# A change to a kernel

A Trainium2 kernel in raw Bass. Each change is traced through the code before it is run; then its result is given, and at the end why.

## The inputs

From the reference program:

~~~python
kernel_name = 'mk_decoder_preln_d1_seqx_r4_38fb36'
~~~

The reference program's inputs, by name, type and shape:

~~~text
x: float32 [8, 256, 256]
ctx_1024: float32 [8, 256, 256]
L0_attn_WA: float32 [256, 256]
L0_attn_WB: float32 [256, 256]
L0_attn_WAf: float32 [256, 256]
L0_attn_WBf: float32 [256, 256]
L0_attn_w1: float32 [1, 256]
L0_attn_w2: float32 [1, 256]
L0_attn_b: float32 [1]
L0_attn_Wc: float32 [1, 256]
L0_xattn_Wq: float32 [256, 256]
L0_xattn_Wk: float32 [256, 256]
L0_xattn_Wv: float32 [256, 256]
L0_ffn_norm_scale: float32 [256]
L0_ffn_w_router: float32 [8, 256]
L0_ffn_w_up: float32 [8, 1408, 256]
L0_ffn_w_down: float32 [8, 256, 704]
~~~

## The kernel

This version passes the check below. Parts that the changes do not touch are left out, as marked.

~~~python
import concourse.bass as bass
from concourse import mybir
from contextlib import ExitStack
P = 128
NBATCH = 8
SEQ = 256
D = 256
NT = NBATCH * SEQ // P
NE = 8
H = 704
HA = 512
HB = H - HA
# ... lines 13 to 20 left out
NSLOT = 2 * NT + NE - 1
# ... lines 22 to 27 left out
def const_layout():
    out = []
    for names in ((("ident", P), ("ones", P), ("last", P), ("edge", 2), ("mhalf", NT), ("minus", NT)),
                  (("mask", 384), ("qcos", SEQ), ("qsin", 2 * SEQ), ("kcos", SEQ), ("ksin", 2 * SEQ)),
                  (("before", P), ("key", NT * NE), ("restart", P), ("steps", P), ("tileno", 40 * NE),
                   ("column", P), ("starts", NSLOT), ("tokno", 2 * NT), ("padrow", 1))):
        at, cols = {}, 0
# ... lines 35 to 39 left out
def build(nc, x, ctxT, wproj, wproj2, w1, w2, gbias, wq, wk, wv, nscale, wr, wup, wdn, consts, consts_b, consts2, xrow_hbm, out):
    fp32, fp16, bf16, i32 = mybir.dt.float32, mybir.dt.float16, mybir.dt.bfloat16, mybir.dt.int32
    ALU, ACT, AX = mybir.AluOpType, mybir.ActivationFunctionType, mybir.AxisListType
    ds = bass.ds
    (at_const, n_const), (at_const_b, n_const_b), (at_route, n_route) = const_layout()
    ctx = ExitStack()
    with ctx:
        def sb(name, shape, dt=fp32):
            return ctx.enter_context(nc.sbuf_tensor(name, shape, dt))
        def sem(name):
            return ctx.enter_context(nc.semaphore(name))
# ... lines 51 to 53 left out
        up_w = expert_w[:, 0:NE * UPC].bitcast(fp16)
        dn_raw = expert_w[:, DN0 + DN_SHIFT:DN0 + DN_SHIFT + (NE - 1) * DNC]
        dn_w = expert_w[:, DN0:DN0 + NE * DNC].bitcast(fp16)
# ... lines 57 to 62 left out
        cst_b = sb("cst_b", [P, n_const_b])
        front = sb("front", [P, 2 * W1 + 3 * 512 + 2 + 2 * NE + 1])
        ident16 = sb("ident16", [P, P], fp16)
        small = sb("small", [P, 64 + 4 * NT + 22 + 88])
        take_idx = sb("take_idx", [P, NSLOT], i32)
        add_idx = sb("add_idx", [P, NSLOT], i32)
        dn_small = sb("dn_small", [P, 6 * NE])
        arena = sb("arena", [P, 8104])
        def view(base, lo, *shape):
            n = 1
            for s in shape:
                n *= s
            v = base[:, lo:lo + n]
            if len(shape) == 2:
                v = v.rearrange("p (a b) -> p a b", a=shape[0])
            if len(shape) == 3:
                v = v.rearrange("p (a b c) -> p a b c", a=shape[0], b=shape[1])
            return v
        def const(name):
            if name in at_const:
                lo, hi = at_const[name]
                return cst[:, lo:hi]
            lo, hi = at_const_b[name]
            return cst_b[:, lo:hi]
        ident = const("ident")
# ... lines 88 to 98 left out
        def route(name):
            lo, hi = at_route[name]
            return cst2[:, lo:hi]
# ... lines 102 to 141 left out
        kr = view(arena, 1024, 2, 2, SEQ)
        qr = view(arena, 2048, 2, 2, SEQ)
        vt = view(arena, 3072, 2, 2, D)
        retT = view(arena, 4096, 384)
        xn = view(arena, 4480, 2, D)
        xnT = view(arena, 5504, 2, SEQ)
        xrow_f = view(front, 0, 2 * D)
        xrow = xrow_f[:, :].bitcast(fp16).rearrange("p (j n) -> p j n", j=2)
        assert 5504 + 512 <= o and 4112 + 2 * W1 + H <= 5332 and o + 2048 <= 8104
        sc = sb("sc", [P, NT, NE])
        def rt(n):
# ... lines 153 to 165 stand in the diff
        tilef = view(arena, o + 3 * NE, 40)
        cmpt = view(arena, o + 3 * NE + 40, 40 * NE)
        o += 3 * NE + 40 + 40 * NE
        in_tile = view(arena, o, NT * NSLOT).bitcast(fp16).rearrange("p (a n) -> p a n", n=NSLOT)
        o += NT * NSLOT
# ... lines 171 to 177 stand in the diff
        xs = view(arena, 0, 2 * XROW).bitcast(fp16).rearrange("p (s n) -> p s n", s=2)
        xsT = view(arena, 1120, 2, 2 * P).bitcast(fp16).rearrange("p s (c n) -> p s c n", c=4)
        sg = view(arena, 1728, H)
        hh = view(arena, 2432, H)
        hT = view(arena, 3136, H).bitcast(fp16).rearrange("p (c n) -> p c n", c=NHS)
        yt = view(arena, 3904, 2, D)
        hs = view(arena, 4416, H).bitcast(fp16)
        hs_high, hs_low_tail, hs_low4, hs_low = hs[:, 0:H], hs[:, H:H + HLAST], hs[:, H + HLAST:H + HLAST + P], hs[:, 2 * H - HA:2 * H]
        pair_scale = view(arena, 5120, NSLOT)
        bank = [ctx.enter_context(nc.psum_tensor(f"bank{i}", [P, 512], fp32)) for i in range(8)]
        s_cst = sem("constants_loaded")
# ... lines 189 to 200 left out
        s_cst2 = sem("routing_constants_loaded")
# ... lines 202 to 216 left out
        s_u2, s_tr2, s_u2T = sem("u2_ready"), sem("u2_transposed"), sem("u2T_ready")
        s_K, s_Q, s_V = sem("k_ready"), sem("q_ready"), sem("v_ready")
        s_rk, s_rq = sem("k_bank_read"), sem("q_bank_read")
        s_kr, s_qr = sem("k_rotated"), sem("q_rotated")
        s_vt = sem("v_copied")
        s_R, s_ret = sem("scores_ready"), sem("retention_ready")
        s_O, s_x2 = sem("retained_ready"), sem("x2_ready")
        s_st3, s_mv3, s_ve3, s_r34 = sem("sums3_ready"), sem("mean_var3_ready"), sem("var_eps3_ready"), sem("scales3_ready")
        s_pp = sem("pool_step")
        s_x2s, s_out0 = sem("x2_plus_skip_ready"), sem("skip_stored")
        s_xh, s_xl, s_xn = sem("xn_high_ready"), sem("xn_low_ready"), sem("xn_ready")
# ... lines 228 to 233 stand in the diff
        s_probs, s_ps = sem("probabilities_stored"), sem("pair_scale_ready")
        s_mark, s_col32, s_tab = sem("pair_marks_ready"), sem("pair_columns_ready"), sem("slot_table_summed")
        s_take = sem("slot_table_ready")
        s_xs = [sem("slot_rows_loaded_0"), sem("slot_rows_loaded_1")]
        s_xsT = [sem("slot_rows_transposed_0"), sem("slot_rows_transposed_1")]
        s_up = sem("up_part_ready")
        s_sg, s_h = sem("silu_ready"), sem("h_part_ready")
        s_hhi, s_hlo = sem("h_high_ready"), sem("h_low_ready")
        s_trh, s_hTa, s_hTb = sem("h_transposed"), sem("hT_first_bank_ready"), sem("hT_second_bank_ready")
        s_y, s_yt = sem("y_ready"), sem("y_copied")
        s_add = sem("y_added")
        spare = sb("spare", [P, 2])
        hT_bank = [bank[4][:, :].bitcast(fp16).rearrange("p (c n) -> p c n", n=P),
                   bank[5][:, 0:3 * P // 2].bitcast(fp16).rearrange("p (c n) -> p c n", n=P)]
        block = ctx.enter_context(nc.Block())
        def at(it, k, d):
            off = k - d
            return (it * 2 + off if off else it * 2), (it + off // 2 if off // 2 else it), off % 2
# ... lines 252 to 263 left out
                    step(it, 1, lo + 1)
            for t in range(hi, n):
                step(t // 2, t % 2, t)
        def raw_chunk(n):
            return up_raw[:, ds(n * 2 * H, 2 * H)]
        def split_source(n):
            if isinstance(n, int) and n >= 2 * NE - 2:
                return up_late[:, (n - 2 * NE + 2) * 2 * H:(n - 2 * NE + 3) * 2 * H]
            return raw_chunk(n)
        def part(n, low):
            return up_w[:, ds(n * UPC + low * 2 * H, 2 * H)]
# ... lines 275 to 285 stand in the diff
        B_STEPS = (NBATCH + 4, 4, 8)
        E_STEPS = (NSLOT + 3, 6, 38)
        SPLIT_E_STEPS = (NSLOT + 3, 14, 38)
        def dn_part(m, low):
            at_m = m * DNC + (DNH if low else 0)
            return dn_w[:, at_m:at_m + DNH]
        def dn_raw_part(m):
            if m >= 2 * NE - 2:
                return dn_late[:, (m - 2 * NE + 2) * DNH:(m - 2 * NE + 3) * DNH]
            return dn_raw[:, m * DNH:(m + 1) * DNH]
        def dn_at(w0, c, low):
            at_c = (c // 3) * DNC + (DNH if low else 0) + (c % 3) * D
            return dn_w[:, ds(w0 + at_c, D)]
        @block.sync
        def _(sp):
# ... lines 301 to 316 left out
            def load_ctx(b, slot):
                sp.dma_start(cT[:, slot], ctxT[ds(b, 1)].rearrange("o (c p) n -> p (o c) n", p=P)).then_inc(s_c[slot], 16)
# ... lines 319 to 322 left out
            sp.dma_start(cst_b[:, :], consts_b).then_inc(s_cstb, 16)
# ... lines 324 to 333 left out
            def step_b(it, k, r):
# ... lines 335 to 347 left out
                if r == NBATCH:
                    sp.wait_ge(s_V, NBATCH)
                    sp.dma_start(cst2, consts2).then_inc(s_cst2, 16)
                    load_down(NE - 1, dn_late, s_dn_late)
                if live(r, 3, NBATCH):
                    b, _, _ = at(it, k, 3)
                    sp.wait_ge(s_xl, b + 1)
                    sp.dma_start(xrow_hbm[ds(b * SEQ, SEQ), 0:D].rearrange("(j p) n -> p j n", p=P),
                                 xrow_f[:, :].rearrange("p (j n) -> p j n", j=2)).then_inc(s_row, 16)
                    sp.wait_ge(s_x2s, b + 1)
                    sp.dma_start(out[ds(b * SEQ, SEQ), :].rearrange("(j p) n -> p j n", p=P), rows[:, ds(b * 2, 2), :]).then_inc(s_out0, 16)
# ... lines 359 to 369 left out
        def _(act):
            act.wait_ge(s_cst, 16)
            nc.scalar.activation(ident16[:, :], ident, ACT.Copy).then_inc(s_sc, 1)
            def square(it, k, r, c):
                if live(r, 2, NE):
# ... lines 375 to 379 left out
                    nc.scalar.activation(squares, raw_chunk(e * 2 + c), ACT.Square, scale=ns_s[:, c:c + 1],
                                         accum_out=sq[:, ds(e * 2 + c, 1)]).then_inc(s_sq, 1)
            def step_a(it, k, r):
                if r == 2:
                    act.wait_ge(s_fw, 96)
                if live(r, 1, NBATCH):
# ... lines 386 to 391 left out
                    for j in range(2):
                        last = nc.scalar.activation(ut[:, 2 * slot + j, 0:D], rows[:, ds(b * 2 + j, 1), :].squeeze(1), ACT.Identity,
# ... lines 394 to 396 left out
                if live(r, 1, NBATCH):
# ... lines 398 to 401 left out
                    nc.scalar.activation(uT[:, 2 * slot:2 * slot + 2, 1:SEQ],
                                         bank[slot][:, :].rearrange("p (c n) -> p c n", c=2)[:, :, 1:SEQ],
                                         ACT.Copy).then_inc(s_uT, 1)
# ... lines 405 to 414 left out
            def high_parts(chunks):
                for n in chunks:
# ... lines 417 to 422 left out
                    nc.scalar.activation(part(n, 0), split_source(n), ACT.Copy, scale=up_scale[:, ds(n, 1)]).then_inc(s_hi, 1)
# ... lines 424 to 433 left out
            def down_high(first, last):
                for m in range(first, last):
                    if m == 0:
                        act.wait_ge(s_dscl, 2)
                        act.wait_ge(s_sqd, NE)
                    if m >= 2:
                        act.wait_ge(s_dlo, m - 1)
                    if m == 2 * NE - 2:
                        act.wait_ge(s_dn_late, 48)
                    nc.scalar.activation(dn_part(m, 0), dn_raw_part(m), ACT.Copy,
                                         scale=dn_scale[:, m // 2:m // 2 + 1]).then_inc(s_dhi, 1)
            def xn_high(b):
# ... lines 446 to 451 stand in the diff
                if 4 <= r <= NBATCH:
                    down_square(r - 1)
                if live(r, 0, NBATCH):
                    b, _, _ = at(it, k, 0)
                    act.wait_ge(s_nb2, b + 1)
                    if r >= 1:
                        act.wait_ge(s_tr2, b)
                    for j in range(2):
                        last = nc.scalar.activation(u2[:, j], rows[:, ds(b * 2 + j, 1), :].squeeze(1), ACT.Identity,
                                                    bias=nb2[:, ds(b * 2 + j, 1)], scale=rstd2[:, ds(b * 2 + j, 1)])
                    last.then_inc(s_u2, 1)
                if live(r, 1, NBATCH):
# ... lines 464 to 467 left out
                    if r >= 3:
                        act.wait_ge(s_O, b - 1)
                    nc.scalar.activation(vt[:, slot], bank[4][:, :].rearrange("p (c n) -> p c n", c=2),
                                         ACT.Copy).then_inc(s_vt, 1)
                if live(r, 0, NBATCH):
# ... lines 473 to 475 left out
                        act.wait_ge(s_Q, b)
                    nc.scalar.activation(u2T, bank[0][:, :].rearrange("p (c n) -> p c n", c=2),
                                         ACT.Copy).then_inc(s_u2T, 1)
                if r in (2, 3):
                    high_parts(split_chunks(it, k, r))
                if live(r, 3, NBATCH):
                    b, _, slot = at(it, k, 3)
                    act.wait_ge(s_tr3, b + 1)
                    if r >= 4:
                        act.wait_ge(s_rtr, b)
                    nc.scalar.activation(xnT, bank[1][:, :].rearrange("p (c n) -> p c n", c=2),
# ... lines 487 to 492 stand in the diff
                        row = rows[:, ds(b * 2 + j, 1), :].squeeze(1)
                        last = nc.scalar.activation(row, row, ACT.Identity, bias=nb3[:, slot, j:j + 1],
                                                    scale=ve3[:, slot, 0, j:j + 1])
                    last.then_inc(s_x2s, 1)
                if r == 1:
                    high_parts(split_chunks(it, k, r))
# ... lines 499 to 523 stand in the diff
            def step_e(it, k, r):
                if live(r, 1, NSLOT):
                    i, _, _ = at(it, k, 1)
                    e = act.snap(act.value_load(tile_e[0:1, ds(i, 1)], min_val=0, max_val=NE - 1))
                if live(r, 3, NSLOT):
                    i, _, slot = at(it, k, 3)
                    act.wait_ge(s_y, i + 1)
                    act.wait_ge(s_ps, i + 1)
                    if r >= 5:
                        act.wait_ge(s_add, 16 * i - 16)
                    nc.scalar.activation(yt[:, slot], bank[7][:, 0:D], ACT.Copy, scale=pair_scale[:, ds(i, 1)]).then_inc(s_yt, 1)
                if live(r, 1, NSLOT):
# ... lines 536 to 539 left out
                    nc.scalar.activation(sg[:, 0:HA], bank[0][:, 0:HA], ACT.Silu, scale=descale[:, ds(e, 1)]).then_inc(s_sg, 1)
                if live(r, 2, NSLOT):
# ... lines 542 to 545 left out
                    nc.scalar.activation(hT[:, 8:NHS], hT_bank[1], ACT.Copy).then_inc(s_hTb, 1)
                if r in UP_SLOT:
                    high_parts([UP_SLOT[r]])
                for m in DN_SLOT.get(r, []):
                    down_high(m, m + 1)
                if live(r, 1, NSLOT):
# ... lines 552 to 555 left out
                    nc.scalar.activation(hs_high[:, 0:HA], hh[:, 0:HA], ACT.Copy).then_inc(s_hhi, 1)
# ... lines 557 to 559 left out
                    nc.scalar.activation(sg[:, HA:H], bank[2][:, 0:HB], ACT.Silu, scale=descale2[:, ds(e, 1)]).then_inc(s_sg, 1)
                    act.wait_ge(s_h, 2 * i + 2)
                    nc.scalar.activation(hs_high[:, HA:H], hh[:, HA:H], ACT.Copy).then_inc(s_hhi, 1)
            steps(act, step_e, *SPLIT_E_STEPS)
        @block.gpsimd
        def _(pool):
# ... lines 566 to 571 left out
            mhalf, minus = const("mhalf"), const("minus")
            def step_a(it, k, r):
# ... lines 574 to 583 left out
                if live(r, 1, NBATCH):
# ... lines 585 to 587 left out
                    nc.gpsimd.tensor_tensor(rows[:, ds(b * 2, 2), :], rows[:, ds(b * 2, 2), :], ut[:, 2 * slot:2 * slot + 2, 0:D],
                                            ALU.add).then_inc(s_xu, 1)
# ... lines 590 to 600 left out
            def step_b(it, k, r):
# ... lines 602 to 604 left out
                if live(r, 1, NBATCH):
                    b, _, slot = at(it, k, 1)
                    for n, (bank_read, rotated, dst) in enumerate(((s_rk, s_kr, kr), (s_rq, s_qr, qr))):
# ... lines 608 to 610 left out
                        nc.gpsimd.tensor_tensor(dst[:, slot], dst[:, slot], rot[:, n], ALU.add).then_inc(rotated, 1)
# ... lines 612 to 615 left out
                if live(r, 2, NBATCH):
# ... lines 617 to 621 left out
                    nc.gpsimd.tensor_tensor(ve3[:, slot, 0], r34[:, slot, 0], const("ones")[:, 0:2], ALU.add)
# ... lines 623 to 626 left out
            pool.wait_ge(s_rd, TILE_LINKS)
            nc.gpsimd.tensor_tensor(marks, in_tile, route("tokno").unsqueeze(2).broadcast_to([P, 2 * NT, NSLOT]),
                                    ALU.mult).then_inc(s_mark, 1)
            pool.wait_ge(s_out0, 16 * NBATCH)
            pool.wait_ge(s_pad, 16)
            pool.wait_ge(s_row, 16 * NBATCH)
            pool.wait_ge(s_probs, 16)
            pool.wait_ge(s_take, 1)
            def take(i):
                if i >= 2:
                    pool.wait_ge(s_xsT[i % 2], 16 * (i // 2))
                    pool.wait_ge(s_ps, i - 1)
                pool.indirect_dma_start(out=xs_row[:, i % 2], out_offset=None, in_=xrow_hbm,
# ... lines 640 to 645 stand in the diff
                    pool.wait_ge(s_add, 16 * i)
                pool.indirect_dma_start(out=out, in_=yt[:, i % 2], in_offset=None,
                                        out_offset=bass.IndirectOffsetOnAxis(ap=add_idx[:, i:i + 1], axis=0),
                                        compute_op=ALU.add).then_inc(s_add, 16)
                if i + 4 < NSLOT:
                    take(i + 4)
            pool.wait_ge(s_add, 16 * NSLOT)
        @block.vector
        def _(dve):
            V = nc.vector
            V.memset(spare[:, 0:1], 0.0)
            dve.wait_ge(s_cst, 16)
            V.memset(wb_s[:, :, D + 1], 0.0)
            V.memset(wbf_s[:, :, D + 1], 0.0)
            def step_a(it, k, r):
                if live(r, 0, NBATCH):
# ... lines 662 to 667 left out
                    for j in range(2):
                        last = V.bn_stats(st6[:, j], rows[:, ds(b * 2 + j, 1), :].squeeze(1))
# ... lines 670 to 675 left out
                    V.tensor_scalar(ve1[:, slot], mv1[:, slot, :, 1], 1e-5, None, ALU.add).then_inc(s_ve, 1)
                if r == 0:
                    dve.wait_ge(s_fw, 96)
                    for n, (w, ww) in enumerate(((wb_s, w1_s), (wbf_s, w2_s))):
                        for c in range(2):
                            last = V.tensor_tensor_reduce(out=bank[6 + n][:, c * D:(c + 1) * D], in0=w[:, c, 0:D], in1=ww,
                                                          scale=1.0, scalar=0.0, op0=ALU.mult, op1=ALU.add, accum_out=w[:, c, D:D + 1])
                    last.then_inc(s_col, 1)
                    dve.wait_ge(s_col, 1)
                    for c in range(2):
                        diagonal = wb_s[:, c, c * P:(c + 1) * P]
                        V.tensor_tensor(diagonal, diagonal, ident, ALU.subtract).then_inc(s_col, 1)
                    for j, (ww, we) in enumerate(((w1_s, w1_edge), (w2_s, w2_edge))):
                        V.tensor_scalar(we, ww, const("edge")[:, j:j + 1], None, ALU.mult).then_inc(s_col, 1)
                if live(r, 3, NBATCH):
# ... lines 691 to 693 left out
                    for j in range(2):
                        last = V.scalar_tensor_tensor(out=rows[:, ds(b * 2 + j, 1), :].squeeze(1),
                                                      in0=bank[2 + 2 * slot + j][:, 0:D], scalar=gam[:, slot, j:j + 1],
                                                      in1=rows[:, ds(b * 2 + j, 1), :].squeeze(1), op0=ALU.mult, op1=ALU.add)
                    last.then_inc(s_x1, 1)
                    wait_apart(dve, (s_x1, b + 1))
                    for j in range(2):
                        last = V.bn_stats(st6[:, 2 + j], rows[:, ds(b * 2 + j, 1), :].squeeze(1))
# ... lines 702 to 707 left out
                    V.tensor_scalar(mean2[:, ds(b * 2, 2)], mv2[:, :, 0], 0.0, None, ALU.add)
                    V.tensor_scalar(ve2[:, ds(b * 2, 2)], mv2[:, :, 1], 1e-5, None, ALU.add).then_inc(s_ve2, 1)
                if live(r, 1, NBATCH):
# ... lines 711 to 716 left out
                    for j, ww in enumerate((w1_edge, w2_edge)):
                        last = V.tensor_tensor_reduce(out=bank[6 + j][:, 0:D], in0=ut[:, 2 * slot + j, 0:D], in1=ww, scale=1.0, scalar=0.0,
                                                      op0=ALU.mult, op1=ALU.add, accum_out=edge_logit[:, slot, j:j + 1])
                    last.then_inc(s_uw, 1)
                    dve.wait_ge(s_uw, b + 1)
                    V.tensor_scalar(gate_bias[:, slot], edge_logit[:, slot], gb_s, None, ALU.add).then_inc(s_gb, 1)
            steps(dve, step_a, *A_STEPS)
            dve.wait_ge(s_fro, 1)
            V.tensor_reduce(fro, bank[1][:, 0:2 * NE].rearrange("p (e c) -> p e c", c=2), AX.X, ALU.add).then_inc(s_scl, 1)
# ... lines 726 to 731 left out
            def low_parts(chunks):
                for n in chunks:
                    dve.wait_ge(s_hi, n + 1)
                    if not isinstance(n, int) or n > 0:
                        dve.wait_ge(s_lo, n)
                    V.scalar_tensor_tensor(out=part(n, 1), in0=split_source(n), scalar=up_scale[:, ds(n, 1)],
                                           in1=part(n, 0), op0=ALU.mult, op1=ALU.subtract).then_inc(s_lo, 1)
            def down_low(first, last):
                for m in range(first, last):
                    dve.wait_ge(s_dhi, m + 1)
                    if m:
# ... lines 743 to 748 stand in the diff
                    V.tensor_scalar(dfro, bank[3][:, 0:NE], 1e-37, None, ALU.max).then_inc(s_dscl, 1)
                if live(r, 2, NBATCH):
                    b, _, slot = at(it, k, 2)
                    dve.wait_ge(s_R, b + 1)
                    if r >= 3:
                        dve.wait_ge(s_O, b)
                    V.tensor_tensor(retT, bank[5][:, 0:384], const("mask"), ALU.mult).then_inc(s_ret, 1)
                if live(r, 1, NBATCH):
                    b, _, slot = at(it, k, 1)
                    for n, (ready, rotated, read, used, dst, cos, sin) in enumerate((
                            (s_K, s_kr, s_rk, s_R, kr, const("kcos"), const("ksin")),
                            (s_Q, s_qr, s_rq, s_R, qr, const("qcos"), const("qsin")))):
# ... lines 761 to 766 left out
                        V.tensor_tensor(dst[:, slot], src, cos.unsqueeze(1).broadcast_to([P, 2, SEQ]), ALU.mult)
                        for m in range(2):
                            last = V.tensor_tensor(rot[:, n, m], src[:, 1 - m], sin[:, m * SEQ:(m + 1) * SEQ], ALU.mult)
# ... lines 770 to 779 left out
                    V.reciprocal(descale, descale).then_inc(s_scl, 1)
                if live(r, 3, NBATCH):
                    b, _, slot = at(it, k, 3)
                    dve.wait_ge(s_pp, 2 * b + 1)
                    if r >= 4:
                        dve.wait_ge(s_tr3, b)
                        dve.wait_ge(s_xl, b)
                    for j in range(2):
                        last = V.tensor_scalar(xn[:, j], rows[:, ds(b * 2 + j, 1), :].squeeze(1), mv3[:, slot, j, 0:1],
                                               r34[:, slot, 1, j:j + 1], ALU.subtract, ALU.mult)
                    last.then_inc(s_xn, 1)
# ... lines 791 to 796 stand in the diff
                    dve.wait_ge(s_O, b + 1)
                    V.tensor_tensor(rows[:, ds(b * 2, 2), :], bank[6][:, :].rearrange("p (j n) -> p j n", j=2),
                                    rows[:, ds(b * 2, 2), :], ALU.add).then_inc(s_x2, 1)
                    wait_apart(dve, (s_x2, b + 1))
                    for j in range(2):
                        last = V.bn_stats(st6[:, 2 + j], rows[:, ds(b * 2 + j, 1), :].squeeze(1))
                    last.then_inc(s_st3, 1)
                    wait_apart(dve, (s_st3, b + 1))
                    for j in range(2):
                        last = V.bn_aggr(mv3[:, slot, j], st6[:, 2 + j])
                    last.then_inc(s_mv3, 1)
                    dve.wait_ge(s_mv3, b + 1)
                    V.tensor_scalar(ve3[:, slot, 0], mv3[:, slot, :, 1], 1e-5, None, ALU.add)
                    V.tensor_scalar(ve3[:, slot, 1], mv3[:, slot, :, 1], XN_VAR, XN_EPS, ALU.mult, ALU.add).then_inc(s_ve3, 1)
                if r in (2, 3, NBATCH + 1):
                    low_parts(split_chunks(it, k, r))
            steps(dve, step_b, *B_STEPS)
            done = [0]
            def link(ins):
                done[0] += 1
                ins.then_inc(s_rd, 1)
# ... lines 818 to 829 stand in the diff
            link(V.scalar_tensor_tensor(out=key1, in0=dsc, scalar=0.0, in1=key, op0=ALU.is_ge, op1=ALU.mult))
            link(V.tensor_reduce(km1, key1, AX.X, ALU.max))
            link(V.tensor_tensor(hot[:, 0], key1, wide(km1), ALU.is_equal))
            link(V.scalar_tensor_tensor(out=s2, in0=hot[:, 0], scalar=-1e30, in1=dsc, op0=ALU.mult, op1=ALU.add))
            link(V.tensor_reduce(m2, s2, AX.X, ALU.max))
            link(V.tensor_tensor(key2, s2, wide(m2), ALU.is_equal))
            link(V.tensor_tensor(key2, key2, key, ALU.mult))
            link(V.tensor_reduce(km2, key2, AX.X, ALU.max))
            link(V.tensor_tensor(hot[:, 1], key2, wide(km2), ALU.is_equal))
            both_ej, cum_ej, excl_ej = (v.rearrange("p (e j) -> p j e", e=NE) for v in (both, cum, excl))
            link(V.tensor_tensor(both_ej, hot[:, 0], hot[:, 1], ALU.add))
            link(V.tensor_tensor_scan(cum, route("restart"), both, 0.0, ALU.mult, ALU.add))
            link(V.tensor_tensor(excl, cum, both, ALU.subtract))
            assert done[0] == MARK_LINKS, done[0]
            dve.wait_ge(s_ex, 1)
# ... lines 845 to 851 stand in the diff
                                 route("steps").rearrange("p (e j) -> p e j", e=NE), ALU.is_gt))
            link(V.tensor_reduce(ntile[:, 1:NE + 1], pick[:, 0:P].rearrange("p (e j) -> p e j", e=NE), AX.X, ALU.add))
            first_slot = route("tileno")[:, 0:NE * NE].rearrange("p (i e) -> p e i", e=NE)[:, 0]
            link(V.tensor_tensor_scan(base, ntile[:, 0:NE], first_slot, 0.0, ALU.add, ALU.max))
            link(V.scalar_tensor_tensor(out=pos.rearrange("p (j e) -> p j e", j=NT), in0=base.unsqueeze(1).broadcast_to([P, NT, NE]),
                                        scalar=float(P), in1=bank[0][:, 0:P].rearrange("p (e j) -> p j e", e=NE),
                                        op0=ALU.mult, op1=ALU.add))
            link(V.tensor_tensor(pick.rearrange("p (n a) -> p n a", n=2), hot.rearrange("p n j e -> p n (j e)"),
                                 pos.unsqueeze(1).broadcast_to([P, 2, P]), ALU.mult))
            link(V.tensor_reduce(posf, pick.rearrange("p (n e) -> p n e", e=NE), AX.X, ALU.add))
            link(V.tensor_copy(posi, posf))
            link(V.tensor_scalar(posi, posi, P - 1, None, ALU.bitwise_and))
            link(V.tensor_copy(slot_col, posi))
            link(V.tensor_tensor(slot_tile, posf, slot_col, ALU.subtract))
            link(V.tensor_tensor(in_tile, slot_tile.unsqueeze(2).broadcast_to([P, 2 * NT, NSLOT]),
                                 starts.unsqueeze(1).broadcast_to([P, 2 * NT, NSLOT]), ALU.is_equal))
# ... lines 868 to 881 stand in the diff
            link(V.tensor_tensor(cmpt[0:1].rearrange("p (i e) -> p i e", e=NE),
                                 base[0:1].unsqueeze(1).broadcast_to([1, 40, NE]),
                                 route("tileno")[0:1].rearrange("p (i e) -> p i e", e=NE), ALU.is_le))
            link(V.tensor_reduce(tilef[0:1], cmpt[0:1].rearrange("p (i e) -> p i e", e=NE), AX.X, ALU.add))
            V.tensor_scalar(tile_e[:, :], tilef[0:1], -1.0, None, ALU.add).then_inc(s_te, 1)
            dve.wait_ge(s_te, 1)
            V.scalar_tensor_tensor(out=y_scale, in0=inv_fro, scalar=256.0, in1=inv_fro, op0=ALU.mult, op1=ALU.mult).then_inc(s_ysc, 1)
            dve.wait_ge(s_ysc, 1)
            V.tensor_tensor(y_scale, y_scale, dn_scale, ALU.mult).then_inc(s_ysc, 1)
# ... lines 891 to 898 stand in the diff
                    i, _, _ = at(it, k, 1)
                    e_h = dve.snap(dve.value_load(tile_e[0:1, ds(i, 1)], min_val=0, max_val=NE - 1))
                if live(r, 0, NSLOT):
                    i, _, _ = at(it, k, 0)
                    e_pair = dve.snap(dve.value_load(tile_e[0:1, ds(i, 1)], min_val=0, max_val=NE - 1))
                if live(r, 2, NSLOT):
                    i, _, _ = at(it, k, 2)
                    dve.wait_ge(s_trh, i + 1)
                    if r >= 3:
                        dve.wait_ge(s_y, i)
                    V.tensor_copy(hT[:, 0:8], hT_bank[0]).then_inc(s_hTa, 1)
                if live(r, 0, NSLOT):
                    i, half, slot = at(it, k, 0)
                    dve.wait_ge(s_xs[slot], 16 * half + 16)
                    V.tensor_tensor(pair_scale[:, ds(i, 1)], xs_row[:, slot, ds(e_pair + D, 1)], y_scale[:, ds(e_pair, 1)],
                                    ALU.mult).then_inc(s_ps, 1)
                if live(r, 1, NSLOT):
                    i, _, _ = at(it, k, 1)
                    for q, (src, cols) in enumerate(((bank[1][:, 0:HA], slice(0, HA)), (bank[2][:, HB:2 * HB], slice(HA, H)))):
# ... lines 918 to 921 left out
                        V.scalar_tensor_tensor(out=hh[:, cols], in0=src, scalar=h_scale[:, ds(e_h, 1)], in1=sg[:, cols],
# ... lines 923 to 931 left out
                    if r in UP_SLOT:
                        low_parts([UP_SLOT[r]])
                    for m in DN_SLOT.get(r, []):
                        down_low(m, m + 1)
            steps(dve, step_e, *SPLIT_E_STEPS)
        @block.tensor
        def _(pe):
            T = nc.tensor
            def transposes(dst, src):
                for c in range(2):
                    for j in range(2):
                        last = T.transpose(dst[:, c * SEQ + j * P:c * SEQ + (j + 1) * P], src(j, c), ident)
                return last
            pe.wait_ge(s_cst, 16)
            def project(slot, j):
                dst = bank[2 + 2 * slot + j][:, 0:W1]
                for c in range(2):
                    T.matmul(dst, uT[:, 2 * slot + c, j * P:(j + 1) * P], wb_s[:, c], start=c == 0, stop=False)
                for c in range(2):
                    last = T.matmul(dst, uT[:, 2 * slot + c, j * P + 1:(j + 1) * P + 1], wbf_s[:, c], start=False,
                                    stop=c == 1 and j == 0)
                if j == 1:
                    last = T.matmul(dst[:, 0:D], const("last"), ut[:, 2 * slot + j, 0:D], start=False, stop=True)
# ... lines 955 to 976 left out
            T.matmul(bank[1][:, 0:2 * NE], const("ones"), sq, start=True, stop=True).then_inc(s_fro, 1)
            def keys(slot):
                for m in range(2):
                    for c in range(2):
                        last = T.matmul(bank[2][:, m * SEQ:(m + 1) * SEQ], wk_s[:, c, m * P:(m + 1) * P], cT[:, slot, c],
                                        start=c == 0, stop=c == 1)
                last.then_inc(s_K, 1)
            def scores(it, k, r):
# ... lines 985 to 989 left out
                for m in range(2):
                    T.matmul(bank[5][:, 0:SEQ], kr[:, slot, m, 0:P], qr[:, slot, m, :], start=m == 0, stop=m == 1)
                for m in range(2):
                    last = T.matmul(bank[5][:, SEQ:SEQ + P], kr[:, slot, m, P:SEQ], qr[:, slot, m, P:SEQ],
                                    start=m == 0, stop=m == 1)
                last.then_inc(s_R, 1)
            def step_b(it, k, r):
                if live(r, 2, NBATCH) and r > 3:
                    scores(it, k, r)
                if live(r, 4, NBATCH):
# ... lines 1000 to 1003 left out
                    pe.wait_ge(s_sc, b + 1)
                    for j in range(2):
                        for c in range(2):
                            last = T.matmul(bank[7][:, j * NE:(j + 1) * NE], xnT[:, c, j * P:(j + 1) * P], wr_s[:, c],
                                            start=c == 0, stop=c == 1)
                    last.then_inc(s_rtr, 1)
# ... lines 1010 to 1014 left out
                if live(r, 1, NBATCH):
# ... lines 1016 to 1023 left out
                    for m in range(2):
                        for c in range(2):
                            last = T.matmul(bank[3][:, m * SEQ:(m + 1) * SEQ], wq_s[:, c, m * P:(m + 1) * P], u2T[:, c],
# ... lines 1027 to 1032 left out
                    for j in range(2):
                        for c in range(2):
                            last = T.matmul(bank[4][:, j * D:(j + 1) * D], cT[:, slot, c, j * P:(j + 1) * P], wv_s[:, c],
# ... lines 1036 to 1045 left out
                if live(r, 2, NBATCH):
# ... lines 1047 to 1051 left out
                    T.matmul(bank[6][:, 0:D], retT[:, 0:P], vt[:, slot, 0], start=True, stop=True)
                    T.matmul(bank[6][:, D:2 * D], retT[:, P:SEQ], vt[:, slot, 0], start=True, stop=False)
                    T.matmul(bank[6][:, D:2 * D], retT[:, SEQ:SEQ + P], vt[:, slot, 1], start=False, stop=True).then_inc(s_O, 1)
                if live(r, 3, NBATCH):
                    b, _, _ = at(it, k, 3)
                    if r == 3:
                        pe.wait_ge(s_scl, 1)
                    pe.wait_ge(s_xn, b + 1)
                    if r >= 4:
                        pe.wait_ge(s_xnT, b)
                    transposes(bank[1], lambda j, c: xn[:, j, c * P:(c + 1) * P]).then_inc(s_tr3, 1)
                if r == NBATCH:
                    pe.wait_ge(s_sqd, NE)
# ... lines 1065 to 1080 stand in the diff
            expert = {}
            def load_expert(name, i, scale):
                e = pe.value_load(tile_e[0:1, ds(i, 1)], min_val=0, max_val=NE - 1)
                expert[name + "_ready"] = pe.snap(e * 2 + 2)
                expert[name] = pe.snap(e * scale)
            def up(i, slot, w0, q, lo, n, between=None):
                for m, (c, a, w) in enumerate(products):
                    if m == 3 and between:
                        between()
                    last = T.matmul(bank[q][:, 0:n], xsT[:, slot, 2 * a + c],
                                    up_w[:, ds(w0 + c * UPC + w * 2 * H + lo, n)],
                                    start=m == 0, stop=m == len(products) - 1)
                last.then_inc(s_up, 1)
            def step_e(it, k, r):
# ... lines 1095 to 1106 left out
                if live(r, 2, NSLOT):
# ... lines 1108 to 1113 left out
                    for c in range(NHS):
                        last = T.transpose(hT_bank[c // 8][:, c % 8], hs[:, c * P:(c + 1) * P], ident16[:, :])
# ... lines 1116 to 1124 left out
                if live(r, 2, NSLOT):
# ... lines 1126 to 1135 left out
                    for c in range(NH - 1):
                        if c == 2 and k == 0 and 4 <= r < NSLOT:
                            load_expert("up", at(it, k, 0)[0], 2 * UPC)
                        T.matmul(y, hT[:, c], dn_at(w_dn, c, 0), start=c == 0, stop=False)
                        T.matmul(y, hT[:, c], dn_at(w_dn, c, 1), start=False, stop=False)
                        T.matmul(y, hT[:, NH if c == NH - 2 else NH + 1 + c], dn_at(w_dn, c, 0), start=False, stop=False)
                    T.matmul(y, hT[:, NH - 1], dn_at(w_dn, NH - 1, 0), start=False, stop=False)
                    T.matmul(y, hT[:, NH - 1], dn_at(w_dn, NH - 1, 1), start=False, stop=True).then_inc(s_y, 1)
            steps(pe, step_e, *E_STEPS)
def constants():
# ... lines 1146 to 1152 left out
    put(a, at1, "ident", np.eye(P))
# ... lines 1154 to 1168 left out
    put(b, at2, "before", p[:, None] < p[None])
    put(a, at1, "ones", 1.0)
# ... lines 1171 to 1174 left out
    put(b, at2, "column", np.arange(P)[None])
# ... lines 1176 to 1179 left out
def kernel(**inputs):
# ... lines 1181 to 1191 left out
    cst, cst_b, cst2 = constants()
    value, gate = v["L0_ffn_w_up"][:, :H], v["L0_ffn_w_up"][:, H:]
    w_up = np.concatenate([gate[:, :HA], value[:, :HA], gate[:, HA:], value[:, HA:]], 1)
    arrays = {
        "x": v["x"],
        "ctxT": np.ascontiguousarray(v["ctx_1024"].transpose(0, 2, 1)),
        "wproj": chunks(v["L0_attn_WB"].T),
        "wproj2": chunks(v["L0_attn_WBf"].T),
# ... lines 1200 to 1202 left out
        "wq": chunks(evens_first(v["L0_xattn_Wq"].T)),
        "wk": chunks(evens_first(v["L0_xattn_Wk"].T)),
        "wv": chunks(v["L0_xattn_Wv"].T),
        "nscale": np.ascontiguousarray(v["L0_ffn_norm_scale"].reshape(2, P).T),
        "wr": chunks(v["L0_ffn_w_router"].T),
# ... lines 1208 to 1211 left out
        "consts_b": cst_b,
# ... lines 1213 to 1221 left out
~~~

## The check

Each version is built for the chip and then run in the instruction-level simulator with its race detector on. The run must end, and the outputs must be finite and agree with the reference within bounds. A version can fail by a data race, a semaphore race, a deadlock, NaN or inf, wrong values, a read of memory that it has not written, or a refusal by the build. The simulator fills memory that was never written with NaN and refuses most reads of bytes that still belong to an earlier tile.

## Change 1, to the kernel above

~~~diff
--- before.py
+++ after.py
@@ -153,13 +153,15 @@
             return view(arena, 128 * n, NT, NE)
         dsc, key1, s2, key2, ex = (rt(n) for n in range(5))
         hot = view(arena, 128 * 5, 2, P).rearrange("p n (j e) -> p n j e", e=NE)
-        both, cum, excl, pos = (view(arena, 128 * n, P) for n in range(7, 11))
+        both, cum, excl = (view(arena, 128 * n, P // 2).bitcast(fp16) for n in range(7, 10))
+        pos = view(arena, 128 * 10, P)
         pick = view(arena, 128 * 11, 2 * P)
+        before16, ones16 = (view(arena, 128 * 13 + 64 * n, P // 2).bitcast(fp16) for n in range(2))
         vec = 128 * 14
         m1, km1, m2, km2, esum, rsum = (view(arena, vec + NT * n, NT) for n in range(6))
         posf = view(arena, vec + 8 * NT, 2 * NT)
-        slot_col, slot_tile = (view(arena, vec + n * NT, NT).bitcast(fp16) for n in (10, 11))
-        posi = view(arena, vec + 18 * NT, 2 * NT).bitcast(i32)
+        posi, slot_col = view(arena, vec + 18 * NT, 2 * NT).bitcast(i32), view(arena, vec + 6 * NT, 2 * NT)
+        slot_tile = view(arena, vec + 10 * NT, NT).bitcast(fp16)
         column, starts = view(arena, vec + 12 * NT, 64).bitcast(fp16), view(arena, vec + 16 * NT, 20).bitcast(fp16)[:, 0:NSLOT]
         o = vec + 20 * NT
         ntile, base = view(arena, o, NE + 1), view(arena, o + 2 * NE, NE)
@@ -171,7 +173,7 @@
         marks = view(arena, o, NT * NSLOT).bitcast(fp16).rearrange("p (a n) -> p a n", n=NSLOT)
         o += NT * NSLOT
         in_col = view(arena, o, NT * P).bitcast(fp16).rearrange("p (a n) -> p a n", n=P)
-        empty = view(arena, 0, NSLOT)
+        empty = view(arena, 7700, NSLOT)
         assert o + NT * P <= 8104
         tile_e = view(arena, 5840, 40).bitcast(i32)[0:1]
         xs_row = view(arena, 0, 2, XROW)
@@ -228,6 +230,7 @@
         s_tr3, s_xnT = sem("xn_transposed"), sem("xnT_ready")
         s_rtr, s_sc = sem("router_ready"), sem("router_scores_copied")
         s_rd = sem("routing_step")
+        s_rc = sem("routing_constants_copied")
         s_ex = sem("exponents_ready")
         s_cnt = sem("counts_ready")
         s_prob, s_te = sem("probabilities_ready"), sem("tile_experts_ready")
@@ -275,11 +278,10 @@
         def split_chunks(it, k, r):
             return [at(it, k, 1)[0]] if live(r, 1, 2 * FRONT) else []
         FRONT = 4
-        MARK_LINKS, TILE_LINKS = 16, 29
-        DN_DRAIN, DN_COUNT = 4, 7
-        UP_GATHER, DN_GATHER = 2 * FRONT + 2, 2 * FRONT + 2
-        UP_SLOT = {1: 10, 3: 11, 4: 12, 6: 13, 9: 14, 11: 15}
-        DN_SLOT = {2: [10], 5: [11], 7: [12, 13], 10: [14], 12: [15]}
+        MARK_LINKS, TILE_LINKS = 14, 27
+        DN_DRAIN, UP_GATHER = 2, 2 * FRONT + 1
+        UP_SLOT = {1: 9, 2: 10, 3: 11, 5: 12, 6: 13, 9: 14, 11: 15}
+        DN_SLOT = {1: [8], 3: [9], 4: [10], 6: [11], 7: [12, 13], 10: [14], 12: [15]}
         DN_ORDER = (1, 2, NE - 1, 0, 3, 4, 5, 6)
         XN_VAR, XN_EPS = (1.0 + 1e-6) / XSCALE ** 2, 1e-5 * 1e-6 / XSCALE ** 2
         A_STEPS = (NBATCH + 3, 4, 8)
@@ -446,6 +448,12 @@
                 if not isinstance(b, int) or b > 0:
                     act.wait_ge(s_row, 16 * b)
                 nc.scalar.activation(xrow[:, :, 0:D], xn, ACT.Copy).then_inc(s_xh, 1)
+            def router_scores(it, k, r):
+                b, _, _ = at(it, k, 4)
+                act.wait_ge(s_rtr, b + 1)
+                nc.scalar.activation(sc[:, ds(b * 2, 2), :],
+                                     bank[7][:, 0:2 * NE].rearrange("p (j e) -> p j e", j=2),
+                                     ACT.Copy).then_inc(s_sc, 1)
             def step_b(it, k, r):
                 if 4 <= r <= NBATCH + 1:
                     high_parts(split_chunks(it, k, r))
@@ -487,6 +495,8 @@
                                          ACT.Copy).then_inc(s_xnT, 1)
                     if r < NBATCH + 2:
                         xn_high(b)
+                    if r == NBATCH + 2:
+                        router_scores(it, k, r)
                     act.wait_ge(s_r34, b + 1)
                     act.wait_ge(s_xn, b + 1)
                     for j in range(2):
@@ -499,25 +509,18 @@
                 if 1 <= r <= 3:
                     down_square(r - 1)
                 if live(r, 4, NBATCH):
-                    b, _, _ = at(it, k, 4)
-                    act.wait_ge(s_rtr, b + 1)
-                    nc.scalar.activation(sc[:, ds(b * 2, 2), :],
-                                         bank[7][:, 0:2 * NE].rearrange("p (j e) -> p j e", j=2),
-                                         ACT.Copy).then_inc(s_sc, 1)
+                    if r != NBATCH + 2:
+                        router_scores(it, k, r)
                     if r == NBATCH + 1:
-                        down_high(0, 2)
-                    if r == NBATCH + 2:
-                        down_high(2, DN_DRAIN)
+                        down_high(0, DN_DRAIN)
                     if r == NBATCH + 3:
-                        xn_high(b)
+                        xn_high(NBATCH - 1)
             steps(act, step_b, B_STEPS[0], B_STEPS[0], B_STEPS[0])
-            down_high(DN_DRAIN, DN_DRAIN + 1)
-            act.wait_ge(s_rd, 4)
+            act.wait_ge(s_rd, 2)
             nc.scalar.activation(ex, dsc, ACT.Exp).then_inc(s_ex, 1)
             nc.scalar.activation(spare[:, 1:2], const("mhalf")[:, 0:1], ACT.Silu)
-            down_high(DN_DRAIN + 1, 2 * FRONT)
+            down_high(DN_DRAIN, 2 * FRONT)
             high_parts(range(2 * FRONT, UP_GATHER))
-            down_high(2 * FRONT, DN_GATHER)
             act.wait_ge(s_te, 1)
             act.wait_ge(s_scl, 6)
             act.wait_ge(s_ysc, 4)
@@ -640,6 +643,7 @@
                                         in_offset=bass.IndirectOffsetOnAxis(ap=take_idx[:, i:i + 1], axis=0)).then_inc(s_xs[i % 2], 16)
             for i in range(4):
                 take(i)
+            pool.wait_ge(s_take, 2)
             for i in range(NSLOT):
                 pool.wait_ge(s_yt, i + 1)
                 if i:
@@ -743,6 +747,14 @@
                         dve.wait_ge(s_dlo, m)
                     V.scalar_tensor_tensor(out=dn_part(m, 1), in0=dn_raw_part(m), scalar=dn_scale[:, m // 2:m // 2 + 1],
                                            in1=dn_part(m, 0), op0=ALU.mult, op1=ALU.subtract).then_inc(s_dlo, 1)
+            def routing_constants():
+                dve.wait_ge(s_cst2, 16)
+                dve.wait_ge(s_O, NBATCH)
+                V.tensor_copy(column, route("column")).then_inc(s_rc, 1)
+                V.tensor_copy(starts, route("starts")).then_inc(s_rc, 1)
+                V.memset(ntile[:, 0:1], 0.0).then_inc(s_rc, 1)
+                V.tensor_copy(before16, route("before")).then_inc(s_rc, 1)
+                V.tensor_copy(ones16, const("ones")).then_inc(s_rc, 1)
             def step_b(it, k, r):
                 if r == NBATCH + 1:
                     dve.wait_ge(s_dfro, 1)
@@ -791,6 +803,7 @@
                 if r == 1 or 4 <= r <= NBATCH:
                     low_parts(split_chunks(it, k, r))
                 if r == NBATCH + 2:
+                    routing_constants()
                     down_low(0, DN_DRAIN)
                 if live(r, 2, NBATCH):
                     b, _, slot = at(it, k, 2)
@@ -818,12 +831,8 @@
                 dve.wait_ge(s_rd, done[0])
             def wide(v):
                 return v.unsqueeze(2).broadcast_to([P, NT, NE])
-            dve.wait_ge(s_cst2, 16)
-            dve.wait_ge(s_O, NBATCH)
-            link(V.tensor_copy(column, route("column")))
-            link(V.tensor_copy(starts, route("starts")))
-            V.memset(ntile[:, 0:1], 0.0)
             key = route("key").rearrange("p (j e) -> p j e", j=NT)
+            dve.wait_ge(s_rc, 5)
             dve.wait_ge(s_sc, NBATCH + 1)
             link(V.tensor_reduce(m1, sc[:, :, :], AX.X, ALU.max))
             link(V.tensor_tensor(dsc, sc[:, :, :], wide(m1), ALU.subtract))
@@ -845,7 +854,6 @@
             link(V.tensor_reduce(esum, ex, AX.X, ALU.add))
             link(V.reciprocal(rsum, esum))
             V.tensor_tensor(ex, ex, wide(rsum), ALU.mult).then_inc(s_prob, 1)
-            down_low(DN_DRAIN, DN_COUNT)
             dve.wait_ge(s_cnt, 1)
             link(V.tensor_tensor(pick[:, 0:P].rearrange("p (e j) -> p e j", e=NE),
                                  bank[1][:, 0:NE].unsqueeze(2).broadcast_to([P, NE, NT]),
@@ -868,14 +876,11 @@
             assert done[0] == TILE_LINKS, done[0]
             dve.wait_ge(s_xl, NBATCH)
             dve.wait_ge(s_rtr, NBATCH)
-            for n in range(4):
-                part_n = slice(8 * n, 8 * n + 8)
-                V.tensor_tensor(in_col[:, part_n], slot_col[:, part_n].unsqueeze(2).broadcast_to([P, 8, P]),
-                                column.unsqueeze(1).broadcast_to([P, 8, P]), ALU.is_equal).then_inc(s_col32, 1)
-            down_low(DN_COUNT, 2 * FRONT)
+            for n in range(2 * NT):
+                V.tensor_scalar(in_col[:, n], column, slot_col[:, n:n + 1], None, ALU.is_equal).then_inc(s_col32, 1)
             table = bank[2][:, 0:NSLOT]
             dve.wait_ge(s_tab, 1)
-            V.tensor_scalar(take_idx[:, :], table, -1.0, 0.0, ALU.add, ALU.max)
+            V.tensor_scalar(take_idx[:, :], table, -1.0, 0.0, ALU.add, ALU.max).then_inc(s_take, 1)
             link(V.tensor_scalar(empty, table, 0.0, route("padrow"), ALU.is_equal, ALU.mult))
             V.scalar_tensor_tensor(out=add_idx[:, :], in0=table, scalar=-1.0, in1=empty,
                                    op0=ALU.add, op1=ALU.add).then_inc(s_take, 1)
@@ -891,8 +896,8 @@
             dve.wait_ge(s_ysc, 2)
             V.reciprocal(y_scale, y_scale).then_inc(s_ysc, 1)
             V.tensor_copy(descale2, descale).then_inc(s_ysc, 1)
+            down_low(DN_DRAIN, 2 * FRONT)
             low_parts(range(2 * FRONT, UP_GATHER))
-            down_low(2 * FRONT, DN_GATHER)
             dve.wait_ge(s_ysc, 4)
             def step_e(it, k, r):
                 if live(r, 1, NSLOT):
@@ -1065,16 +1070,19 @@
                     pe.wait_ge(s_rq, NBATCH)
                     T.matmul(bank[3][:, 0:NE], const("ones"), sqd, start=True, stop=True).then_inc(s_dfro, 1)
             steps(pe, step_b, *B_STEPS)
+            pe.wait_ge(s_rc, 5)
             pe.wait_ge(s_rd, MARK_LINKS)
-            T.matmul(bank[1][:, 0:NE], const("ones"), cum.rearrange("p (e j) -> p e j", e=NE)[:, :, NT - 1], start=True, stop=True)
-            T.matmul(bank[0][:, 0:P], route("before"), both, start=True, stop=False)
-            T.matmul(bank[0][:, 0:P], const("ones"), excl, start=False, stop=True).then_inc(s_cnt, 1)
+            T.matmul(bank[1][:, 0:NE], ones16, cum.rearrange("p (e j) -> p e j", e=NE)[:, :, NT - 1], start=True, stop=True)
+            T.matmul(bank[0][:, 0:P], before16, both, start=True, stop=False)
+            T.matmul(bank[0][:, 0:P], ones16, excl, start=False, stop=True).then_inc(s_cnt, 1)
             pe.wait_ge(s_mark, 1)
             for n in range(2 * NT):
-                if n % 8 == 0:
-                    pe.wait_ge(s_col32, n // 8 + 1)
+                if n % 4 == 0:
+                    pe.wait_ge(s_col32, n + 4)
                 last = T.matmul(bank[2][:, 0:NSLOT], in_col[:, n], marks[:, n], start=n == 0, stop=n == 2 * NT - 1)
             last.then_inc(s_tab, 1)
+            for n in range(4):
+                T.matmul(bank[3][:, :], ident, cst_b[:, 0:512], start=True, stop=True)
             pe.wait_ge(s_dscl, 1)
             pe.wait_ge(s_te, 1)
             products = [(c, a, w) for c in range(2) for a, w in ((0, 0), (0, 1), (1, 0))]
~~~

### Trace

1. Diff in order.
- Views: `both`, `cum`, `excl` become fp16; `before16`, `ones16` are new; `slot_col` becomes fp32 at a new place; `slot_tile` moves.
- `empty` moves from 0 to 7700.
- `s_rc` is added. Link totals become 14 and 27. `DN_DRAIN`, `UP_GATHER`, `UP_SLOT`, `DN_SLOT` change.
- ACT: `router_scores` is factored out and moved at r=10; the exp wait becomes `s_rd` 2; down parts are regrouped.
- Pool: a new wait for `s_take` 2.
- DVE: `routing_constants` runs at r=10; `in_col` is built by 32 `tensor_scalar`; `take_idx` signals `s_take`; down parts move.
- PE: fp16 count matmuls, new `s_rc` and `s_col32` waits, four extra matmuls into bank 3.

2. Arena map, NT=16, NE=8, NSLOT=39, in 4-byte columns. `both` 896..960, `cum` 1024..1088, `excl` 1152..1216, `pos` 1280..1408, `pick` 1408..1664, `before16` 1664..1728, `ones16` 1728..1792. With vec=1792: `rsum` ends at 1888, `slot_col` 1888..1920, `posf` 1920..1952, `slot_tile` 1952..1968, `column` 1984..2048, `starts` 2048..2068, `posi` 2080..2112, `ntile` 2112..2121, `base` 2128..2136. Nothing overlaps in this printed set. `in_tile` 2496..3120, `marks` 3120..3744, `in_col` 3744..5792.

3. Could fp16 lose a count? `both` is 0 or 1, `cum` is at most 16 and `excl` at most 16. The 0/1 masks are exact and the sums (up to 2048) form in fp32 PSUM. Each matmul now has fp16 on both sides. `slot_tile` holds multiples of 128 up to 4864, exact in fp16. The scan writes an fp16 output from fp32 `route("restart")` and fp16 `both`; VectorE computes in fp32 internally. Whether the builder objects to an fp16 scan output, the Trainium skill does not say; no printed line forbids it.

4. `routing_constants` at r=10 writes 1664..2121, inside `kr` and `qr`. Are those bytes still read? The last scores (b=7) run at r=9 and precede `s_O` 8, and the function waits `dve.wait_ge(s_O, NBATCH)`. Pool's last add into `kr`/`qr` feeds those scores. `s_O` 8 was already needed by DVE's r=9 x2 block, so no new cycle. `s_cst2` comes from SP at r=8 behind `s_V` 8, with no need of DVE r=10. `xn` (from 4480) is untouched.

5. Readers: DVE waits `s_rc` 5 before the links, PE waits it before `ones16` and `before16`. Five increments are written: column, starts, ntile, before16, ones16. Pool reads `marks` inputs behind `s_rd` 27, later than all of them.

6. Link count: m1, dsc, key1, km1, hot0, s2, m2, key2, key2 product, km2, hot1, both, cum, excl = 14. Then esum, rsum, pick, ntile, base, pos, pick, posf, posi, and, slot_col, slot_tile, in_tile = 27. ACT's `s_rd` 2 is exactly dsc.

7. `router_scores` at r=10 has b=6. ACT waits `s_rtr` 7, already demanded by the `xnT` copy of b=7. PE issues router b=6 first in its r=10 step. For b=7 at r=11, PE waits `s_sc` 8: one from `ident16` plus seven copies, and the r=10 copy supplies the seventh. The total reaches 9, which DVE wants. `xn_high(NBATCH - 1)` equals the old b=7. Each earlier trip, for instance r=6 with b=2, still takes the `r != NBATCH + 2` branch.

8. `in_col`: 32 instructions each add 1; PE waits 4, 8, up to 32 before the matching groups. Trip n=0 needs 0..3, n=16 needs 20, n=28 needs 32. Column values 0..127 (fp16) compare with an fp32 [P,1] scalar, a form VectorE supports. `slot_col` was linked, so the scalar is not stale. The `s_xl` and `s_rtr` waits protecting `xn` and `xnT` remain.

9. `s_take`: value 1 lets Pool gather into `xs_row` from 0. Would that hit `empty`? It moved to 7700..7739, beyond every printed expert-phase view (`pair_scale` ends 5159, `tile_e` 5880). Earlier tenants near 7700 come from left-out lines; the printed assertion `o + 2048 <= 8104` fits front-phase scratch. DVE reaches this write after waits on the finished step B. `ex` lies at 512..640 and its store is closed by `s_probs` 16. Between `s_take` 1 and its slot loop the DVE reads `empty`, `base`, `route` and other buffers, none of them in the arena below 1120. `add_idx` is guarded by `pool.wait_ge(s_take, 2)` before the first scatter. DVE increments both in order, so value 1 can only mean `take_idx`.

10. Could Pool block before that wait? take(2) needs `s_ps` 1 from DVE slot 0 and `s_xsT` 16; DVE needs nothing from the scatter to reach slot 0. No cycle.

11. Overwrites by earlier gathers: `xsT` at 1120..1632 covers `excl`, `pos`, `pick`, all consumed by link 27. `sg` at 1728 covers `ones16`, `column` and `base`; ACT waits `s_te` 1, after the last `base` read, and PE's read of `ones16` precedes `s_cnt`.

12. Down parts: ACT 0,1 at r=9, then 2..7; DVE 0,1 at r=10, then 2..7 after the `y_scale` work. ACT's high 2 needs `s_dlo` 1, high 3 needs 2, high 4 needs 3 and stalls until DVE's low 2. Does DVE need ACT there? It needs `s_ex` (given before), `s_cnt`, `s_tab`, and `s_dhi` 3, already issued. It closes without a cycle. Up part 8 follows on both engines.

13. Slots: up 9..15 and down 8..15 each appear once and ascending. Slot 7 has 12 and 13: high 13 needs `s_dlo` 12, supplied through slot 6. Expert 4 needs up 9, ready in slot 1. If `tileno` holds slot numbers, expert e starts at slot e or later, so 10, 11 by slot 3 and 12, 13 by slot 6 are in time. Down 9 at 3 and down 11 at 6 precede the y reads of experts 4 and 5 at steps 7 and 8. Parts 14 and 15 keep their slots. The constant lines are left out, but up finishing slots are not later than before for experts 4 to 6. Down part 11 moves by one slot and part 10 by two, within that margin.

14. Extra matmuls: bank 3 last held `sqd` sums, read by DVE at r=9 into `dfro`. PE has since waited `s_rc`, `s_rd` and `s_col32`, all later DVE increments, and ScalarE/VectorE queues are strict FIFO. The whole-bank write is 512 fp32, one bank as the PSUM page allows. `cst_b[:, 0:512]` is mask plus part of qcos, finite; DVE used the mask long before, so its load is ordered transitively. Could a later DMA reuse `cst_b`? Printed lines show none, and the `s_V` gate of `cst2` matches wq/wk/wv being free instead. No result is read.

15. Weighing: no fault appears on any traced path. The riskiest access is the early gather over arena 0, closed by `empty` at 7700 with `pool.wait_ge(s_take, 2)` for `add_idx`. Residual doubt lies in unseen aliases and the fp16 scan output. The forecast is that the version passes.

Verdict before the run: it passes the check (chance of passing: 82 in 100).

### Result

The version passed the check. It also gave the right result on a Trainium2 chip.

## Why change 1 passed

A near version failed with a data race:

~~~text
RaceCondition: Single-core race (core 0)
WRITE(arena) without proper synchronization with prior op WRITE(arena) which is DVE instruction #414, but this WRITE is only synchronized with DVE instructions through #413. The current op is SDMA packets on SWDGE queue 0 (qPoolDynamic) engines 0,1,2,3,4,5,6,7,8,9,10,11,12,13,14,15 (#1 on engine 0).
[cut]
~~~

From that version to this one:

~~~diff
--- before.py
+++ after.py
@@ -174,5 +174,5 @@
         o += NT * NSLOT
         in_col = view(arena, o, NT * P).bitcast(fp16).rearrange("p (a n) -> p a n", n=P)
-        empty = view(arena, 0, NSLOT)
+        empty = view(arena, 7700, NSLOT)
         assert o + NT * P <= 8104
         tile_e = view(arena, 5840, 40).bitcast(i32)[0:1]
~~~

The easiest place to break was the early release of the row gathers. `V.tensor_scalar(take_idx[:, :], table, -1.0, 0.0, ALU.add, ALU.max).then_inc(s_take, 1)` satisfies `pool.wait_ge(s_take, 1)`, so Pool may start writing `xs_row = view(arena, 0, 2, XROW)` while DVE still writes `empty` and reads it for `add_idx`. Before the change, the only `s_take` increment was on the `add_idx` instruction, so every gather was ordered behind `empty`, even with `empty` at arena 0.

The line that keeps the change right is `empty = view(arena, 7700, NSLOT)`: columns 7700 to 7738, clear of the gather target. `add_idx` itself is covered by the new `pool.wait_ge(s_take, 2)` before the first scatter.

The near version differs only in `empty = view(arena, 0, NSLOT)`. Its message names an SWDGE write to `arena` unordered with the write of DVE #414 and synchronized only through #413. These are likely the `empty` write and the `take_idx` write just before it. The rule comes from the code and the message: a semaphore increment on a compute instruction covers that instruction and the earlier compute instructions of its engine, not the next one.

The trace in hindsight. The forecast was right. Step 9 decided it: early gather, `empty` moved, `s_take` 2 before the scatter. Step 13 has two false statements. "y reads of experts 4 and 5 at steps 7 and 8": the y matmuls stand under `live(r, 2, NSLOT)`, so slots 4 and 5 give steps 6 and 7; down parts 9 and 11, at 3 and 6, still come first. "not later than before for experts 4 to 6": expert 4's part 9 moved from before the slot loop to slot 1; experts 5 and 6 still finish at 3 and 6. Steps 9, 13 and 14 leaned partly on left-out lines (earlier tenants near 7700, `tileno` contents, `cst_b` reuse). The pass settles those and the fp16 scan output for this kernel, with the right result also seen on the chip.

To carry over. When a semaphore increment is moved earlier so that a DMA can start sooner, list every later instruction of the producer that still writes or reads scratch, and check that none of it shares bytes with the DMA's destination.
